# A change to a kernel

A Trainium2 kernel in raw Bass. Each change is traced through the code before it is run; then its result is given, and at the end why.

## The inputs

From the reference program:

~~~python
kernel_name = 'mk_lm_tower_d2_tok_ids512_r4_9d9d85'
~~~

The reference program's inputs, by name, type and shape:

~~~text
x: int32 [8, 256]
L0_tok_embed: float32 [8000, 128]
L0_tok_Wq: float32 [4, 128, 128]
L0_tok_bq: float32 [4, 128]
L0_tok_Wk: float32 [4, 128, 128]
L0_tok_bk: float32 [4, 128]
L0_tok_Wv: float32 [4, 128, 128]
L0_tok_bv: float32 [4, 128]
L0_tok_Wo: float32 [4, 128, 128]
L0_tok_bo: float32 [4, 128]
L0_tok_W1: float32 [4, 128, 512]
L0_tok_b1: float32 [4, 512]
L0_tok_W2: float32 [4, 512, 128]
L0_tok_b2: float32 [4, 128]
L0_tok_g1: float32 [4, 128]
L0_tok_be1: float32 [4, 128]
L0_tok_g2: float32 [4, 128]
L0_tok_be2: float32 [4, 128]
L0_tok_gf: float32 [128]
L0_tok_bf: float32 [128]
L0_attn_norm_gamma: float32 [128]
L0_attn_norm_beta: float32 [128]
L0_attn_w_qkv: float32 [128, 48]
L0_attn_w_out: float32 [16, 128]
L0_attn_b_out: float32 [128]
L0_attn_w_conv: float32 [1, 1, 33, 1]
L0_ffn_pin_w: float32 [256, 128]
L0_ffn_pin_b: float32 [128]
L0_ffn_router_w: float32 [128, 8]
L0_ffn_router_b: float32 [8]
L0_ffn_w1: float32 [8, 128, 512]
L0_ffn_b1: float32 [8, 512]
L0_ffn_w2: float32 [8, 512, 128]
L0_ffn_b2: float32 [8, 128]
L0_ffn_pout_w: float32 [128, 256]
L0_ffn_pout_b: float32 [256]
L0_ffn_ln_g: float32 [128]
L0_ffn_ln_b: float32 [128]
L1_attn_Wq: float32 [8, 128, 128]
L1_attn_bq: float32 [8, 128]
L1_attn_Wk: float32 [8, 128, 128]
L1_attn_bk: float32 [8, 128]
L1_attn_Wv: float32 [8, 128, 128]
L1_attn_bv: float32 [8, 128]
L1_attn_Wo: float32 [1024, 128]
L1_ffn_r_w1: float32 [128, 32]
L1_ffn_r_b1: float32 [32]
L1_ffn_r_w2: float32 [32, 3]
L1_ffn_r_b2: float32 [3]
L1_ffn_wq0: float32 [128, 128]
L1_ffn_wk0: float32 [128, 128]
L1_ffn_wv0: float32 [128, 128]
L1_ffn_wo0: float32 [128, 128]
L1_ffn_wq1: float32 [128, 128]
L1_ffn_wk1: float32 [128, 64]
L1_ffn_wv1: float32 [128, 64]
L1_ffn_wo1: float32 [128, 128]
L1_ffn_wq2: float32 [128, 128]
L1_ffn_wk2: float32 [128, 16]
L1_ffn_wv2: float32 [128, 16]
L1_ffn_wo2: float32 [128, 128]
~~~

## The kernel

This version passes the check below. Parts that the changes do not touch are left out, as marked.

~~~python
from contextlib import ExitStack
import concourse.bass as bass
from concourse import mybir
class Names:
    pass
F32 = mybir.dt.float32
BF16 = mybir.dt.bfloat16
I32 = mybir.dt.int32
ACT = mybir.ActivationFunctionType
ALU = mybir.AluOpType
AX = mybir.AxisListType
P = 128
B, S, D = 8, 256, 128
TOK = B * S
TILES = TOK // P
PAIRS = B // 2
PW = 2 * S
H, DK = 8, 16
SLOT = 32
EPS = 1e-5
LAYERS = 4
VOCAB = 8000
QPARTS = (0, 0, 0, 1, 1, 2)
KPARTS = (0, 1, 2, 0, 1, 0)
NG = len(QPARTS)
MROW = NG * DK
class Link:
    def __init__(self, eng, sem):
        self.eng, self.sem, self.n = eng, sem, 0
    def mark(self, ins):
        ins.then_inc(self.sem, 1)
        self.n += 1
        return self.n
    def wait(self, n=None):
        self.eng.wait_ge(self.sem, self.n if n is None else n)
    def step(self, ins):
        self.mark(ins)
        self.wait()
def bank_turns(order, uses):
    turns, n = {}, 0
    for item in order:
        for key in uses(item):
            turns[key] = (n % 2, n // 2)
            n += 1
    return turns
def step_items(b, ffn, first, last):
    end, pairs = (B, PAIRS) if last else (3 * B, 3 * PAIRS)
    extra = {u: [] for u in range(8)}
    if b % 2 == 0 and b // 2 + 2 < pairs:
        extra[5 if ffn else 0].append(("A", b // 2 + 2))
        extra[6 if ffn else 1].append(("V", b // 2 + 2))
    if b + 1 < end:
        extra[1].append(("MT", b + 1))
        extra[3].append(("ML", b + 1))
    if not (first and b < 1) and b - 1 < end:
        extra[2].append(("T1", b - 1))
        extra[4].append(("T2", b - 1))
    g = b // 2 - 1
    if b % 2 == 0 and not (first and g < 0) and g < pairs:
        extra[6].append(("C1", g))
    if ffn and b % 2 == 0 and not (first and g < 1) and g - 1 < pairs:
        extra[1].insert(0, ("N", "C4", g - 1))
        extra[3].append(("C5", g - 1))
    g = (b - 3) // 2
    if ffn and b % 2 == 1 and not (first and g < 0) and g < pairs:
        extra[0].append(("N", "C1", g))
        extra[3].append(("C2", g))
        for c, u in enumerate((4, 5, 6, 6)):
            extra[u].append(("C3", g, c))
        extra[7].append(("C4", g))
    items = []
    for u in range(8):
        if b < end:
            items.append(("S", b, u))
            if b + 2 < end:
                items.append(("M", b + 2, u))
            if u % 2 == 1 and u >= 3:
                items.append(("AV", b, u // 2 - 1))
        items += extra[u]
    if b < end:
        items += [("AV", b, 3), ("O", b)]
    return items
TURN_AT = 4
def layer_start(ffn, steps):
    order = [("A", 0), ("V", 0), ("A", 1), ("V", 1)]
    order += [("M", 0, u) for u in range(8)] + [("MT", 0), ("ML", 0)]
    order += [("M", 1, u) for u in range(8)]
    return order + [x for b in range(steps) for x in step_items(b, ffn, True, not ffn)]
def layer_turn():
    return [x for b in range(TURN_AT, TURN_AT + B) for x in step_items(b, True, False, False)]
def layer_end():
    return [x for b in range(TURN_AT, B + 3) for x in step_items(b, True, False, True)]
def bank_uses(item):
    kind, at = item[0], item[1]
    if kind == "A":
        return [("Aq", at), ("Ak", at)]
    if kind == "C3":
        return [item]
    if kind in ("V", "MT", "T1", "T2", "C1", "C2", "C4", "C5"):
        return [(kind, at)]
    return []
def emit_stages(nc, m, w, sem, ffn, order, out_dram=None):
    turn = bank_turns(order, bank_uses)
    at_turn = {v: k for k, v in turn.items()}
    index, made = {}, {}
    for item in order:
        kind = item[:2] if item[0] == "N" else item[0]
        index[item] = made.get(kind, 0)
        made[kind] = index[item] + 1
    norms = [x for x in order if x[0] in ("C1", "C4")]
    ln_index = {key: n for n, key in enumerate(norms)}
    applied = {(x[1], x[2]): n for n, x in enumerate(y for y in order if y[0] == "N")}
    slot = {"C1": 0, "C4": 1}
    turned = {"C1": "C2", "C4": "C5"}
    parity = {}
    for item in order:
        if item[0] == "MT":
            parity[item] = sum(1 for x in parity if x[1] % 2 == item[1] % 2)
    halves = [(0, PW, 0)] if ffn else [(0, S, 0), (S, S, 1)]
    def lin(key):
        return m.lin[turn[key][0]]
    def bank_ready(eng, key):
        if key in turn:
            bank, n = turn[key]
            eng.wait_ge(sem["lin_ready"][bank], n + 1)
    def done(eng, name, key, each=1, more=0):
        if key in index:
            eng.wait_ge(sem[name], each * (index[key] + 1) - more)
    def read_out(key):
        kind, at = key[0], key[1]
        if kind == "Aq":
            return sem["q_ready"], 4 * index[("A", at)] + 2
        if kind == "Ak":
            return sem["q_ready"], 4 * index[("A", at)] + 4
        if kind == "V":
            return sem["v_ready"], index[("V", at)] + 1
        if kind == "C3":
            return (sem["hid_dve"] if key[2] % 2 else sem["hid_act"]), index[key] // 2 + 1
        if kind in ("C1", "C4") and ffn:
            return sem["sum_ready"], ln_index[(kind, at)] + 1
        return {"MT": sem["mrow_sb"], "T1": sem["otok_ready"], "T2": sem["oT_ready"], "C1": sem["out_ready"],
                "C2": sem["x1T_ready"], "C5": sem["xT_ready"]}[kind], index[(kind, at)] + 1
    def bank_free(eng, key):
        bank, n = turn[key]
        if n:
            eng.wait_ge(*read_out(at_turn[(bank, n - 1)]))
    with nc.Block() as block:
        @block.sync
        def _(sp):
            stored = [0]
            def pack(g, t):
                sp.wait_ge(sem["split_done"], 2 * index[("A", g)] + t + 1)
                cols = slice((g % PAIRS) * PW, (g % PAIRS + 1) * PW)
                sp.dma_start(m.scratch[t, :, :, cols].rearrange("a p n -> p a n"), m.parts[:, t, g % 2]
                             ).then_inc(sem["parts_stored"], 16)
                stored[0] += 16
                sp.wait_ge(sem["parts_stored"], stored[0])
                if t == 0:
                    done(sp, "av_done", ("AV", 2 * (g - PAIRS) + 1, 3))
                for i, part in enumerate(KPARTS if t else QPARTS):
                    sp.dma_start(m.packed[i * DK:(i + 1) * DK, t, g % PAIRS],
                                 m.scratch[t, part, :, cols].rearrange("(h d) n -> d h n", h=H)
                                 ).then_inc(sem["packed"][g % PAIRS], 16)
            if ffn:
                w.load_first(sp)
            for item in order:
                kind, at = item[0], item[1]
                if kind == "A":
                    pack(at, 0)
                    pack(at, 1)
                elif kind == "C1" and not ffn:
                    sp.wait_ge(sem["out_ready"], index[item] + 1)
                    sp.dma_start(out_dram[at], m.rbuf[:, at % 2]).then_inc(sem["stored"][at % 2], 16)
                elif kind == "C4" and at == PAIRS - 1 and ("C1", PAIRS) in index:
                    bank_ready(sp, ("C4", at))
                    w.load_products(sp)
                    sp.wait_ge(sem["res_x"], index[("N", "C4", at)] + 1)
                    sp.wait_ge(sem["xT_ready"], index[("C5", at)] + 1)
                    w.load_vectors(sp)
            if not ffn:
                for i in range(2):
                    sp.wait_ge(sem["stored"][i], 16 * (PAIRS // 2))
            for item in order:
                if item[0] == "A":
                    sp.wait_ge(sem["packed"][item[1] % PAIRS], 16 * 2 * NG)
            for i in range(2):
                n = sum(1 for x in parity if x[1] % 2 == i)
                if n:
                    sp.wait_ge(sem["mrow"][i], 16 * n)
            if ffn:
                for name, n in w.loading:
                    sp.wait_ge(sem[name], 16 * n)
        @block.tensor
        def _(pe):
            def use(key):
                bank_free(pe, key)
                return lin(key)
            def filled(key, ins):
                ins.then_inc(sem["lin_ready"][turn[key][0]], 1)
            for item in order:
                kind, at = item[0], item[1]
                if kind == "A":
                    g = at % PAIRS
                    if at == w.first_pair:
                        pe.wait_ge(sem["w_proj"], 16)
                    if not ffn:
                        pe.wait_ge(sem["weights_chosen"], at + 1)
                    done(pe, "xT_ready", ("C5", at - PAIRS))
                    for key, wt in ((("Aq", at), w.q), (("Ak", at), w.k)):
                        bank = use(key)
                        for c0, cn, hb in halves:
                            ins = pe.matmul(bank[:, c0:c0 + cn], wt(2 * g + hb),
                                            m.xT[:, g * PW + c0:g * PW + c0 + cn], start=True, stop=True)
                        filled(key, ins)
                elif kind == "V":
                    g = at % PAIRS
                    bank = use(("V", at))
                    for i in range(4):
                        ins = pe.matmul(bank[:, i * P:(i + 1) * P], m.xT[:, g * PW + i * P:g * PW + (i + 1) * P],
                                        w.v(2 * g + i // 2), start=True, stop=True)
                    filled(("V", at), ins)
                elif kind == "M":
                    b, u = at, item[2]
                    g, n, qt = b // 2, index[item], u // 4
                    c = (b % 2) * S
                    if u == 0 and ("A", g) in index:
                        pe.wait_ge(sem["packed"][g % PAIRS], 16 * 2 * NG)
                    if n >= 3:
                        pe.wait_ge(sem["max_taken"], n - 2)
                    for i in range(2):
                        h = 2 * (u % 4) + i
                        ins = pe.matmul(m.mbank[:, n % 3, i * S:(i + 1) * S],
                                        m.packed[0:MROW, 0, g % PAIRS, h, c + qt * P:c + (qt + 1) * P],
                                        m.packed[0:MROW, 1, g % PAIRS, h, c:c + S], start=True, stop=True)
                    ins.then_inc(sem["max_scores"], 1)
                elif kind == "MT":
                    key = ("MT", at)
                    bank = use(key).bitcast(BF16)
                    if ("M", at, 7) in index:
                        pe.wait_ge(sem["mparts_done"], index[("M", at, 7)] // 8 + 1)
                    for qt in range(2):
                        ins = pe.transpose(bank[0:3 * H, qt * P:(qt + 1) * P], m.mparts[:, at % 2, qt, :],
                                           m.identb[:, :])
                    filled(key, ins)
                elif kind == "S":
                    b, u = at, item[2]
                    g, n = b // 2, index[item]
                    hq, kt, hp = u // 4, (u // 2) % 2, u % 2
                    c = (b % 2) * S
                    if u == 0 and ("MT", b) in parity:
                        pe.wait_ge(sem["mrow"][b % 2], 16 * (parity[("MT", b)] + 1))
                    if n >= 2:
                        pe.wait_ge(sem["probs_ready"], n - 1)
                    for i in range(2):
                        h = 4 * hq + 2 * hp + i
                        ins = pe.matmul(m.sbank[:, n % 2, i * S:(i + 1) * S],
                                        m.packed[0:MROW + 3, 1, g % PAIRS, h, c + kt * P:c + (kt + 1) * P],
                                        m.packed[0:MROW + 3, 0, g % PAIRS, h, c:c + S], start=True, stop=True)
                    ins.then_inc(sem["scores_ready"], 1)
                elif kind == "AV":
                    b, j = at, item[2]
                    hq, kt = j // 2, j % 2
                    n = index[("S", b, 2 * j)]
                    pe.wait_ge(sem["probs_ready"], n + 2)
                    if j == 0:
                        done(pe, "v_ready", ("V", b // 2))
                        done(pe, "o_copied", ("O", b - 1))
                    for i in range(4):
                        ins = pe.matmul(m.obank[SLOT * i:SLOT * (i + 1), hq * S:(hq + 1) * S],
                                        m.v[:, (2 * b + kt) % TILES, 4 * hq + i, :],
                                        m.probs[:, (n + i // 2) % 6, (i % 2) * S:(i % 2 + 1) * S],
                                        start=(kt == 0), stop=(kt == 1))
                    ins.then_inc(sem["av_done"], 1)
                elif kind == "T1":
                    key = ("T1", at)
                    bank = use(key)
                    done(pe, "o_copied", ("O", at))
                    for qt in range(2):
                        for hq in range(2):
# ... lines 280 to 325 left out
        def _(act):
            chain = Link(act, sem["act_chain"])
            for item in order:
                kind, at = item[0], item[1]
                if kind == "A":
                    g = at
                    if g == w.first_pair:
                        act.wait_ge(sem["w_vec"], 16)
                        chain.step(act.mul(m.bq4[:, :], w.bq, DK ** -0.5))
                    for t, key in enumerate((("Aq", g), ("Ak", g))):
                        bank_ready(act, key)
                        done(act, "split_done", ("A", g - 2), 2, 1 - t)
                        done(act, "parts_stored", ("A", g - 2), 32, 16 * (1 - t))
                        scale = DK ** -0.5 if t == 0 else 1.0
                        bias = (m.bq4[:, 0:1] if t == 0 else w.bk) if ffn else 0.0
                        fn = ACT.Identity if ffn else ACT.Copy
                        act.activation(m.qf[:, t, g % 2], lin(key)[:, :], fn, bias=bias, scale=scale
                                       ).then_inc(sem["q_ready"], 1)
# ... lines 344 to 398 left out
        def _(dve):
            chain = Link(dve, sem["dve_chain"])
            if not ffn:
                w.choose(dve, chain, 0)
            def norm(key):
# ... lines 404 to 422 left out
            def apply(kind, at):
                k = slot[kind]
                if (kind, at) in ln_index:
                    dve.wait_ge(sem["rstd_ready"], ln_index[(kind, at)] + 1)
                bank_ready(dve, (turned[kind], at - 1))
                done(dve, "res_x1" if kind == "C1" else "res_x", ("N", kind, at - 1))
                for i in range(4):
                    ins = dve.tensor_scalar(m.xhat[:, k, i, :], m.rbuf[:, k, i, :], m.mv[:, k, i, 0:1],
                                            m.rstd[:, k, i:i + 1], ALU.subtract, ALU.mult)
                ins.then_inc(sem["xhat_ready"], 1)
            for item in order:
# ... lines 434 to 441 left out
                elif kind == "V":
                    if not ffn and at + 1 < PAIRS:
                        w.choose(dve, chain, at + 1)
                    key = ("V", at)
# ... lines 446 to 450 left out
                    src = lin(key)[:, :].rearrange("p (a h d) -> p a h d", a=4, h=H)
                    if ffn:
                        for i in range(4):
                            ins = dve.tensor_tensor(out[:, i], src[:, i], w.bv_bc.rearrange("p (h d) -> p h d", h=H), ALU.add)
# ... lines 455 to 475 left out
                elif kind == "T1":
# ... lines 477 to 481 left out
                    dve.tensor_tensor(m.otok[:, at % 2].rearrange("p q (h d) -> p (q h) d", h=H), src[:, :, 0:DK],
                                      m.recip[:, at % 2].unsqueeze(2).broadcast_to([P, 2 * H, DK]), ALU.mult
                                      ).then_inc(sem["otok_ready"], 1)
                elif kind == "C1" and not ffn:
                    key = ("C1", at)
                    bank_ready(dve, key)
# ... lines 488 to 505 left out
        def _(pool):
            chain = Link(pool, sem["pool_chain"])
            for item in order:
                kind, at = item[0], item[1]
                if kind == "A":
# ... lines 511 to 519 left out
                    if ffn:
# ... lines 521 to 523 left out
                        R = m.R[:, 4 * (g % PAIRS):4 * (g % PAIRS) + 4, :]
                        pool.tensor_tensor(R, R, bc4(w.bo_bc), ALU.add).then_inc(sem["res_bo"], 1)
                elif ffn and kind in ("C1", "C4"):
                    n, k = ln_index[(kind, at)], slot[kind]
                    pool.wait_ge(sem["stats_ready"], n + 1)
# ... lines 529 to 534 left out
                elif kind == "N":
                    kind, at = item[1:]
                    R = m.R[:, 4 * (at % PAIRS):4 * (at % PAIRS) + 4, :]
# ... lines 538 to 544 left out
NORM_SEMS = ("stats_ready rstd_ready xhat_ready h_ready lin_ready0 lin_ready1 xT_ready bias_added sum_ready loaded loaded_ahead dve_chain "
             "pool_chain").split()
def emit_norms(nc, m, sem, kinds, res=None, final=None, affine=None, turn=True):
    items = [(k, step - 2 * lag) for step in range(PAIRS + 2 * len(kinds)) for lag, k in enumerate(kinds)
             if 0 <= step - 2 * lag < PAIRS]
    index = {item: n for n, item in enumerate(items)}
    group = lambda buf, g: buf[:, 4 * g:4 * g + 4, :]
    source = {"F": m.R, "G": m.X, "X": m.R, "N": m.X}
# ... lines 553 to 555 left out
    with nc.Block() as block:
        @block.sync
        def _(sp):
            for dst, src in m.loads:
                sp.dma_start(dst, src).then_inc(sem["loaded"], 16)
            for dst, src in m.loads_ahead:
                sp.dma_start(dst, src).then_inc(sem["loaded_ahead"], 16)
            if m.loads_ahead:
                sp.wait_ge(sem["loaded_ahead"], 16 * len(m.loads_ahead))
        @block.vector
        def _(dve):
            chain = Link(dve, sem["dve_chain"])
            def finish(n):
                k, g = items[n]
                if k == "X" and res is not None:
                    dve.wait_ge(sem["xhat_ready"], n + 1)
# ... lines 572 to 574 left out
                T, R = group(m.T, g), group(m.R, g)
# ... lines 576 to 580 left out
                else:
                    dve.wait_ge(sem["bias_added"], g + 1)
                    dve.tensor_tensor(R, R, T, ALU.add).then_inc(sem["h_ready"], 1)
            for n, (k, g) in enumerate(items):
                if k == "X" and len(kinds) > 1:
                    dve.wait_ge(sem["h_ready"], g + 1)
# ... lines 587 to 598 left out
                if n:
                    finish(n - 1)
            finish(len(items) - 1)
        @block.gpsimd
        def _(pool):
            chain = Link(pool, sem["pool_chain"])
            pool.wait_ge(sem["loaded"], 16 * len(m.loads))
            def add_bias(g):
                pool.tensor_tensor(group(m.R, g), group(m.R, g), bc4(final[1]), ALU.add).then_inc(sem["bias_added"], 1)
            for n, (k, g) in enumerate(items):
# ... lines 609 to 616 left out
                if k == last and res is not None and res != "x":
                    R = group(m.R, g)
# ... lines 619 to 621 left out
        def _(pe):
            for g in range(PAIRS if turn else 0):
                pe.wait_ge(sem["xhat_ready"], index[(last, g)] + 1)
                if g >= 2:
                    pe.wait_ge(sem["xT_ready"], g - 1)
                for i in range(4):
                    ins = pe.transpose(m.bank[g % 2][:, i * P:(i + 1) * P], group(dest[last], g)[:, i], m.ident[:, :])
                ins.then_inc(sem["lin_ready0"], 1)
        @block.scalar
        def _(act):
            act.wait_ge(sem["loaded"], 16 * len(m.loads))
            def turn_out(g):
                act.wait_ge(sem["lin_ready0"], g + 1)
                out = m.xT[:, g * PW:(g + 1) * PW]
                if affine:
                    act.activation(out, m.bank[g % 2][:, :], ACT.Identity, scale=affine[0], bias=affine[1]
                                   ).then_inc(sem["xT_ready"], 1)
                else:
                    act.activation(out, m.bank[g % 2][:, :], ACT.Copy).then_inc(sem["xT_ready"], 1)
            for n, (k, g) in enumerate(items):
                act.wait_ge(sem["rstd_ready"], n + 1)
                if k == "N" and "F" in kinds:
# ... lines 644 to 652 left out
NYS_SEMS = ("loaded sums_ready toeplitz_loaded qk_ready qk_copied v_ready v_copied landmarks_ready sims_ready shifted exps a_ready "
            "turned turned_copied a3v_ready a3v_copied row_max all_max scaled z_step z_act z_dve w_ready w_copied "
            "outT_ready outT_copied y_ready y_added consts dve_chain pool_chain act_chain").split()
LM = 64
LG = S // LM
PINV_ITERS = 6
KSIZE = 33
def nystrom(nc, m, t, sem, settle, banks, stack):
    def sb(name, shape, dt=F32):
        return stack.enter_context(nc.sbuf_tensor(name, shape, dt))
# ... lines 663 to 682 left out
    with nc.Block() as block:
        @block.sync
        def _(sp):
            sp.wait_ge(sem["consts"], 1)
            for i in range(2):
                sp.dma_start(wout[i * DK:(i + 1) * DK, i, :], t.all["L0_attn_w_out"]).then_inc(sem["loaded"], 16)
            sp.dma_start(toep[:, :, :], t.taps).then_inc(sem["toeplitz_loaded"], 16)
# ... lines 690 to 728 left out
            def product(bank, left, right, hf, sem_inc=None):
                for g in (2 * hf, 2 * hf + 1):
                    ins = pe.matmul(banks[:, bank, (g % 2) * P:(g % 2 + 1) * P], left[:, g, :], right[:, g, :],
                                    start=True, stop=True)
                return ins
# ... lines 734 to 798 left out
        def _(act):
            for g in range(PAIRS):
                for i, (dst, scale) in enumerate(((qT, DK ** -0.5), (kT, 1.0))):
                    act.wait_ge(sem["qk_ready"], 2 * g + i + 1)
                    act.activation(dst[:, g * PW:(g + 1) * PW], banks[0:DK, i, :], ACT.Copy, scale=scale
                                   ).then_inc(sem["qk_copied"], 1)
            act.wait_ge(sem["v_ready"], 1)
            act.activation(v[:, :, :, :, :].rearrange("p a b c d -> p (a b c d)"), banks[:, 2, 0:TILES * DK], ACT.Copy
                           ).then_inc(sem["v_copied"], 1)
            for n, a in enumerate((a2[:, :, :], a3[:, :, :], a1[:, :, :, :, :])):
                act.wait_ge(sem["shifted"], n + 1)
                act.activation(a, a, ACT.Exp).then_inc(sem["exps"], 1)
            act.wait_ge(sem["turned"], 1)
            act.activation(a2T[:, :, :].rearrange("p g n -> p (g n)"), banks[:, 3, :], ACT.Copy).then_inc(sem["turned_copied"], 1)
            def copy_half(dst, hf, n):
                act.wait_ge(sem["z_step"], n)
                act.activation(dst[:, 2 * hf:2 * hf + 2, :].rearrange("p g n -> p (g n)"), banks[:, 2 * hf + 1, 0:2 * P],
                               ACT.Copy).then_inc(sem["z_act"], 1)
# ... lines 817 to 842 left out
        def _(pool):
            pool.memset(a2D[:, :, :], 0.0)
            pool.memset(wv[:, :, :], 0.0)
            pool.memset(wout[:, :, :], 0.0).then_inc(sem["consts"], 1)
            pool.wait_ge(sem["row_max"], 1)
            pool.partition_all_reduce(allmax[:, 0:2], rowcol[:, 8:10], P, bass.bass_isa.ReduceOp.max).then_inc(sem["all_max"], 1)
            for n in (1, 2):
                src, dst, c, G = views[n]
                pool.wait_ge(sem["exps"], n + 1)
                pool.wait_ge(sem["sums_ready"], n)
                pool.tensor_tensor(dst, dst, sums[:, c:c + G].unsqueeze(2).broadcast_to(list(dst.shape)), ALU.mult
                                   ).then_inc(sem["a_ready"], 1)
        @block.vector
        def _(dve):
            chain = Link(dve, sem["dve_chain"])
            for i, c in enumerate((7.0, 15.0, 3.25)):
                ins = dve.tensor_scalar(eyes[:, i, :], m.ident[:, :], c, None, ALU.mult)
            chain.step(ins)
# ... lines 861 to 864 left out
            def shift(n):
                src, dst, c, G = views[n]
                dve.wait_ge(sem["sims_ready"], n + 1)
                chain.step(dve.tensor_reduce(mx[:, c:c + G], src, AX.X, ALU.max))
                dve.tensor_tensor(dst, src, mx[:, c:c + G].unsqueeze(2).broadcast_to(list(dst.shape)), ALU.subtract
                                  ).then_inc(sem["shifted"], 1)
            def sum_up(n):
                src, dst, c, G = views[n]
                dve.wait_ge(sem["exps"], n + 1)
                chain.step(dve.tensor_reduce(sums[:, c:c + G], dst, AX.X, ALU.add))
                return dve.reciprocal(sums[:, c:c + G], sums[:, c:c + G])
# ... lines 876 to 915 left out
            for g in range(PAIRS):
                dve.wait_ge(sem["y_ready"], g + 1)
                for kt in range(2):
                    R = m.R[:, 4 * g:4 * g + 4, :].rearrange("p (b k) d -> p k b d", k=2)[:, kt]
# ... lines 920 to 923 left out
MOE_SEMS = ("loaded fwd_loaded rf_ready rf_copied h_psum hT_ready logits_ready chosen weights_exp gates_ready gates_turned gates_copied "
            "bias_ready bias_added experts_loaded w2_odd up_ready hid_ready down_ready down_added irf_ready irf_copied ot_ready ot_copied "
            "dve_chain pool_chain act_chain").split()
EXPERTS = 8
FREQ = S // 2 + 1
MT_ = B * P
MTOK = MT_ + B
MTILES = B + 1
CHUNKS = ((0, PW), (PW, PW), (2 * PW, B))
def frequency_experts(nc, m, t, sem, settle, banks, stack):
    def sb(name, shape, dt=F32):
        return stack.enter_context(nc.sbuf_tensor(name, shape, dt))
# ... lines 936 to 950 left out
    def up_weights(j, expert):
        return ((w1[:, j, :], t.all["L0_ffn_w1"][expert].rearrange("a p n -> (a p) n")),
                (b1[:, j, :], t.all["ffn_b1"][expert].rearrange("a p n -> (a p) n")))
    def w2_weights(j, expert):
        return w2[:, j], t.all["L0_ffn_w2"][expert].rearrange("a (c p) n -> p (a c) n", p=P)
    with nc.Block() as block:
# ... lines 957 to 971 left out
        def _(pe):
# ... lines 973 to 981 left out
            pe.wait_ge(sem["loaded"], 16 * 10)
            for c, (c0, cn) in enumerate(CHUNKS):
                for r in range(2):
                    ins = pe.matmul(banks[:, 2 + c, 0:cn], pin[:, r, :], xf[:, r, c0:c0 + cn], start=(r == 0), stop=(r == 1))
# ... lines 986 to 1003 left out
        def _(act):
# ... lines 1005 to 1009 left out
            act.wait_ge(sem["loaded"], 16 * 10)
            for c, (c0, cn) in enumerate(CHUNKS):
                act.wait_ge(sem["h_psum"], c + 1)
                act.activation(hT[:, c0:c0 + cn], banks[:, 2 + c, 0:cn], ACT.Identity, bias=cols[:, 0:1]
# ... lines 1014 to 1020 left out
        def _(pool):
            pool.memset(hT[:, MTOK:], 0.0).then_inc(sem["hT_ready"], 1)
        @block.vector
        def _(dve):
# ... lines 1025 to 1029 left out
            chain.step(dve.tensor_tensor(lg[:, :, :], banks[:, 5, 0:MTILES * EXPERTS].rearrange("p (i e) -> p i e", e=EXPERTS),
                                         every(rb[:, 0, :]), ALU.add))
            for k, oh in enumerate((oh1, oh2)):
                chain.step(dve.tensor_reduce(top[:, k, :], lg[:, :, :], AX.X, ALU.max))
                chain.step(dve.tensor_tensor(key[:, :, :], lg[:, :, :], wide(top[:, k, :]), ALU.is_equal))
# ... lines 1035 to 1053 left out
    def one(expert):
        return bass.ds(expert, 1)
# ... lines 1056 to 1058 left out
            def _(sp):
                sp.dma_start(*w2_weights(1, one(odd))).then_inc(sem["w2_odd"], 16)
                if ahead is not None:
                    for j in range(2):
                        sp.wait_ge(sem["hid_ready"], 9 * (j + 1))
                        for dst, src in up_weights(j, one(ahead[j])):
                            sp.dma_start(dst, src).then_inc(sem["experts_loaded"], 16)
                    sp.wait_ge(sem["down_ready"], 3)
                    sp.dma_start(*w2_weights(0, one(ahead[0]))).then_inc(sem["experts_loaded"], 16)
                    sp.wait_ge(sem["experts_loaded"], 16 * 5)
                sp.wait_ge(sem["w2_odd"], 16)
# ... lines 1070 to 1085 left out
                def down(j):
                    pe.wait_ge(sem["hid_ready"], 9 * (j + 1))
                    for i in range(MTILES):
                        n = 3 * j + i // 4
                        if i % 4 == 0 and n >= 2:
                            pe.wait_ge(sem["down_added"], n - 1)
                        rows = P if i < B else B
                        out = banks[0:rows, 4 + n % 2, (i % 4) * P:(i % 4 + 1) * P]
                        for c in range(4):
                            ins = pe.matmul(out, hid[:, j, c, i * P:i * P + rows], w2[:, j, c, :], start=(c == 0), stop=(c == 3))
                        if i % 4 == 3 or i == B:
                            ins.then_inc(sem["down_ready"], 1)
# ... lines 1098 to 1140 left out
            def out_proj(b):
                pe.wait_ge(sem["irf_copied"], b + 1)
                if b % 2 == 0 and b >= 4:
                    pe.wait_ge(sem["ot_copied"], b // 2 - 1)
                for kt in range(2):
                    o = banks[:, 2 + (b // 2) % 2, ((b % 2) * 2 + kt) * P:((b % 2) * 2 + kt + 1) * P]
                    for r in range(2):
                        pe.matmul(o, yT[:, b % 2, r * S + kt * P:r * S + (kt + 1) * P], pout[:, r, :], start=(r == 0), stop=False)
                    ins = pe.matmul(o, ramp[:, kt * P:(kt + 1) * P], poutb[:, :], start=False, stop=True)
                if b % 2:
                    ins.then_inc(sem["ot_ready"], 1)
# ... lines 1152 to 1161 left out
        def _(act):
            for b in range(B):
                act.wait_ge(sem["irf_ready"], b + 1)
                if b >= 2 and b % 2 == 0:
                    act.wait_ge(sem["ot_ready"], b // 2)
                act.activation(yT[:, b % 2, :], banks[:, b % 2, :], ACT.Copy).then_inc(sem["irf_copied"], 1)
        @block.vector
        def _(dve):
            for g in range(PAIRS):
                dve.wait_ge(sem["ot_ready"], g + 1)
                dve.tensor_copy(m.X[:, 4 * g:4 * g + 4, :].rearrange("p i d -> p (i d)"), banks[:, 2 + g % 2, :]
                                ).then_inc(sem["ot_copied"], 1)
    settle()
def moe_constants():
# ... lines 1176 to 1185 left out
    arrays = {"fwd": fwd.reshape(2, P, 2 * FREQ).transpose(1, 0, 2), "inv": np.concatenate([cos[:-1], sin[:-1]], axis=1),
              "inv8": inv8, "ramp": np.stack([cos.sum(0), sin.sum(0)])}
    return {k: np.ascontiguousarray(v.astype(np.float32)) for k, v in arrays.items()}
WIDE_SEMS = ("heads_loaded vo_copied lin_ready0 lin_ready1 q_ready v_ready sc_ready max_ready "
             "exp_ready turned0 turned1 turned_dve turned_act av_ready added rows_ready dve_chain pool_chain act_chain").split()
WH = 8
TR = 2
HEAD_LOADS = 4
def head_loads(t, m, j, head):
    return ((m.l1_wqk[:, j], t.all["l1_qk"][head].rearrange("a p i n -> (a p) i n")),
            (m.l1_cols[:, j, :], t.all["l1_cols"][head].rearrange("a p i -> (a p) i")),
            (m.l1_wvT[:, j], t.all["l1_vT"][head].rearrange("a p n -> (a p) n")),
            (m.l1_wo[:, j], t.all["l1_o"][head].rearrange("a p n -> (a p) n")))
def wide_attention(nc, m, t, sem, settle, banks, stack, last_loads):
    def sb(name, shape, dt=F32):
        return stack.enter_context(nc.sbuf_tensor(name, shape, dt))
# ... lines 1202 to 1209 left out
    def project_items(j):
        return [("VO", j)] + [("P", j, g, i) for g in range(PAIRS) for i in range(3)]
# ... lines 1212 to 1214 left out
    for n in range(len(units) + 2):
        if n < len(units):
            order.append(("SC", n))
        if 1 <= n <= len(units):
            order.append(("T", n - 1))
        if n >= 2:
            order.append(("AV", n - 2))
        for _ in range(2):
            if later and n >= 1:
                order.append(later.pop(0))
    assert not later
    uses = [x for x in order if x[0] in ("VO", "P")]
    turn = {key: (n % 2, n // 2) for n, key in enumerate(uses)}
    at_turn = {v: k for k, v in turn.items()}
    sc, tr, av, lin = banks[:, 0:2, :], banks[:, 2:4, :], banks[:, 4:6, :], banks[:, 6:8, :]
    def turn_of_heads(next_heads):
        def read_out(key):
            if key[0] == "VO":
                return sem["vo_copied"], 2 * key[1] + 2
            j, g, i = key[1:]
            return (sem["v_ready"], 4 * j + g + 1) if i == 2 else (sem["q_ready"], 8 * j + 2 * g + i + 1)
        def ready(eng, key):
            eng.wait_ge(sem["lin_ready0"] if turn[key][0] == 0 else sem["lin_ready1"], turn[key][1] + 1)
        with nc.Block() as block:
            @block.sync
            def _(sp):
                if next_heads is not None:
                    for j in range(2):
                        sp.wait_ge(sem["q_ready"], 8 * (j + 1))
                        sp.wait_ge(sem["vo_copied"], 2 * j + 2)
                        for dst, src in head_loads(t, m, j, next_heads[j]):
                            sp.dma_start(dst, src).then_inc(sem["heads_loaded"], 16)
                    sp.wait_ge(sem["heads_loaded"], 16 * 2 * HEAD_LOADS)
                else:
                    for dst, src in last_loads:
                        sp.dma_start(dst, src).then_inc(sem["heads_loaded"], 16)
                    sp.wait_ge(sem["heads_loaded"], 16 * len(last_loads))
            @block.gpsimd
            def _(pool):
                if next_heads is None:
                    pool.memset(m.packed[MROW:MROW + 3, 1, :, :, :], 1.0)
            @block.tensor
            def _(pe):
                def use(key):
                    bank, n = turn[key]
                    if n:
                        pe.wait_ge(*read_out(at_turn[(bank, n - 1)]))
                    return lin[:, bank, :]
                def filled(key, ins):
                    ins.then_inc(sem["lin_ready0"] if turn[key][0] == 0 else sem["lin_ready1"], 1)
# ... lines 1265 to 1352 left out
            def _(dve):
                chain = Link(dve, sem["dve_chain"])
                for item in order:
# ... lines 1356 to 1374 left out
                    elif item[0] == "AV":
# ... lines 1376 to 1384 left out
                        for qt in range(2):
                            R = m.R[:, 2 * b + qt, :]
# ... lines 1387 to 1393 left out
ROUTE_SEMS = "mean_ready r1_ready r1_copied r2_ready hot_ready spread_ready weights_chosen route_chain".split()
OPTIONS = 3
RH = 32
def route_memory(nc, t, stack):
    r = Names()
    def sb(name, shape):
        return stack.enter_context(nc.sbuf_tensor(name, shape, F32))
# ... lines 1401 to 1434 left out
        def _(act):
            act.activation(m.v[:, :, :, DK + 1:SLOT], m.ident[:, 0:1].unsqueeze(2).unsqueeze(3).broadcast_to([P, TILES, H, SLOT - DK - 1]),
                           ACT.Copy, scale=0.0)
            act.activation(m.v[:, :, :, DK:DK + 1], m.ident[:, 0:1].unsqueeze(2).unsqueeze(3).broadcast_to([P, TILES, H, 1]),
                           ACT.Copy, scale=0.0, bias=1.0)
        @block.tensor
        def _(pe):
            pe.wait_ge(sem["mean_ready"], 1)
            pe.matmul(banks[0:RH, 0, 0:B], rw1[:, :], mean[:, :], start=True, stop=True).then_inc(sem["r1_ready"], 1)
            pe.wait_ge(sem["r1_copied"], 1)
            pe.matmul(banks[0:B, 1, 0:OPTIONS], r1[:, :], rw2[:, :], start=True, stop=True).then_inc(sem["r2_ready"], 1)
            pe.wait_ge(sem["hot_ready"], 1)
            pe.matmul(banks[:, 2, 0:B * OPTIONS], ones[:, :], diag[:, :, :].rearrange("p b o -> p (b o)"), start=True, stop=True
                      ).then_inc(sem["spread_ready"], 1)
# ... lines 1449 to 1467 left out
def bc4(row):
    return row.unsqueeze(1).broadcast_to([P, 4, D])
def counters(nc, stack, names):
    made = [(n, stack.enter_context(nc.semaphore(n))) for n in names]
    first, last = made[0][1].num, made[-1][1].num
    assert last - first == len(made) - 1
    return dict(made), range(first, last + 1)
LAYER_SEMS = ("gathered0 gathered1 gathered2 gathered3 w_proj w_rest w_vec w_bc w_rows lin_ready0 lin_ready1 q_ready second_part split_done parts_stored packed0 packed1 packed2 packed3 "
# ... lines 1476 to 1478 left out
def build(nc, t, out):
    with ExitStack() as stack:
        def sb(name, shape, dt=F32):
            return stack.enter_context(nc.sbuf_tensor(name, shape, dt))
# ... lines 1483 to 1491 left out
        def settle():
            nc.all_engine_barrier(sems_to_clear=all_sems)
# ... lines 1494 to 1498 left out
        banks = stack.enter_context(nc.psum_tensor("banks", [P, 8, PW], F32))
# ... lines 1500 to 1536 left out
def packed_memory(nc, stack, prefix):
    return stack.enter_context(nc.sbuf_tensor(prefix + "packed", [P, 2, PAIRS, H, PW], BF16))
def attention_memory(nc, m, banks, stack, prefix):
    def sb(name, shape, dt=F32):
        return stack.enter_context(nc.sbuf_tensor(prefix + name, shape, dt))
# ... lines 1542 to 1548 left out
    m.scratch = nc.dram_tensor(prefix + "qk_parts", [2, 3, P, TOK], BF16)
    m.max_scratch = nc.dram_tensor(prefix + "max_parts", [2, 3, H, S], BF16)
# ... lines 1551 to 1560 left out
def tok_transformer(nc, m, t, sem, settle, banks, stack):
    def sb(name, shape, dt=F32):
        return stack.enter_context(nc.sbuf_tensor(name, shape, dt))
# ... lines 1564 to 1578 left out
        def _(sp):
            sp.dma_start(ids[:, :], t.ids).then_inc(sem["w_vec"], 16)
            sp.dma_start(m.ident[:, :], t.ident).then_inc(sem["w_proj"], 16)
            sp.dma_start(pe_sb[:, :, :], t.positions.rearrange("(i p) d -> p i d", p=P)).then_inc(sem["w_bc"], 16)
# ... lines 1583 to 1607 left out
        def _(pool):
            pool.wait_ge(sem["q_ready"], 1)
            for i in range(TILES):
                pool.indirect_dma_start(m.R[:, i, :], None, t.embed,
                                        bass.IndirectOffsetOnAxis(ap=ids[:, i:i + 1], axis=0)
                                        ).then_inc(gathered[i // 4], 16)
        @block.tensor
        def _(pe):
            pe.wait_ge(sem["w_proj"], 16)
            for g in range(PAIRS):
                pe.wait_ge(sem["sum_ready"], g + 1)
                if g >= 2:
                    pe.wait_ge(sem["xT_ready"], g - 1)
                for i in range(4):
                    ins = pe.transpose(m.lin[g % 2][:, i * P:(i + 1) * P], m.R[:, 4 * g + i, :], m.ident[:, :])
                ins.then_inc(sem["lin_ready"][0], 1)
        @block.scalar
        def _(act):
            for g in range(PAIRS):
                act.wait_ge(sem["lin_ready"][0], g + 1)
                act.activation(m.xT[:, g * PW:(g + 1) * PW], m.lin[g % 2], ACT.Copy).then_inc(sem["xT_ready"], 1)
# ... lines 1629 to 1636 left out
        def load_projections(sp):
            sp.dma_start(wproj[:, 0:3, :], t.tok_proj[layer].rearrange("a p c n -> (a p) c n")[:, 0:3, :]
                         ).then_inc(sem["w_proj"], 16)
            sp.dma_start(vec[:, 0:2], t.tok_cols[layer].rearrange("a p n -> (a p) n")[:, 0:2]).then_inc(sem["w_vec"], 16)
            sp.dma_start(bc[:, 0:2, :], t.tok_rows[layer][:, 0:2, :].broadcast_to([P, 2, D])).then_inc(sem["w_bc"], 16)
        def load_products(sp):
            sp.dma_start(wproj[:, 3, :], t.tok_proj[layer].rearrange("a p c n -> (a p) c n")[:, 3, :]
                         ).then_inc(sem["w_rest"], 16)
            sp.dma_start(wff1[:, :], t.all["L0_tok_W1"][layer].rearrange("a p n -> (a p) n")).then_inc(sem["w_rest"], 16)
            sp.dma_start(wff2[:, :, :], t.all["L0_tok_W2"][layer].rearrange("a (c p) n -> p (a c) n", p=P)
                         ).then_inc(sem["w_rest"], 16)
        def load_vectors(sp):
            sp.dma_start(vec[:, 2:10], t.tok_cols[layer].rearrange("a p n -> (a p) n")[:, 2:10]).then_inc(sem["w_rows"], 16)
            sp.dma_start(bc[:, 2:7, :], t.tok_rows[layer][:, 2:7, :].broadcast_to([P, 5, D])).then_inc(sem["w_rows"], 16)
        return load_projections, load_products, load_vectors
    first_loads = loads_of(slice(0, 1))
    def load_all(sp):
        for load in first_loads:
            load(sp)
# ... lines 1656 to 1667 left out
_TOK_COLS = ("bq", "bk", "g1", "be1", "g2", "be2")
_TOK_ROWS = ("bv", "bo", "b2", "g1", "be1", "g2", "be2")
def shape_constants():
    import numpy as np
    import math
    pos = np.arange(S, dtype=np.float32)[:, None]
    div = np.exp(np.arange(0, D, 2, dtype=np.float32) * np.float32(-math.log(10000.0) / D)).astype(np.float32)
    ang = (pos * div).astype(np.float32)
    pe = np.zeros((S, D), np.float32)
    pe[:, 0::2], pe[:, 1::2] = np.sin(ang), np.cos(ang)
    return {"positions": pe, "ident": np.eye(P, dtype=np.float32)}
def kernel(**inputs):
# ... lines 1680 to 1682 left out
    nc = _bacc.Bacc("TRN2", target_bir_lowering=False, num_devices=1)
    arrays = {k: _np.array(v) for k, v in inputs.items() if k != "x"}
    arrays["ids"] = _np.ascontiguousarray(_np.asarray(inputs["x"]).reshape(TILES, P).T)
    tok = {k[7:]: v for k, v in arrays.items() if k.startswith("L0_tok_")}
    arrays["tok_proj"] = _np.stack([tok[n] for n in ("Wq", "Wk", "Wv", "Wo")], axis=2)
    arrays["tok_cols"] = _np.concatenate([_np.stack([tok[n] for n in _TOK_COLS], axis=2),
# ... lines 1689 to 1707 left out
    arrays["gqa_w"] = _np.stack([_np.concatenate([arrays[f"L1_ffn_wq{i}"], wide(arrays[f"L1_ffn_wk{i}"]),
                                                  wide(arrays[f"L1_ffn_wv{i}"]), arrays[f"L1_ffn_wo{i}"]], axis=1)
                                 for i in range(OPTIONS)], axis=1)
    arrays = {k: _np.ascontiguousarray(v) for k, v in arrays.items()}
    aps = {k: nc.dram_tensor("in_" + k, v.shape, mybir.dt.from_np(v.dtype), kind="ExternalInput").ap()
           for k, v in arrays.items()}
    t = Names()
    t.ids, t.ident, t.positions, t.embed = aps["ids"], aps["ident"], aps["positions"], aps["L0_tok_embed"]
    t.tok_proj, t.tok_cols, t.tok_rows = aps["tok_proj"], aps["tok_cols"], aps["tok_rows"]
    t.attn_rows, t.attn_cols, t.taps, t.all = aps["attn_rows"], aps["attn_cols"], aps["taps"], aps
    out = nc.dram_tensor("out", (B, S, D), F32, kind="ExternalOutput").ap()
    build(nc, t, out)
    r = _run(nc, [{"in_" + k: v for k, v in arrays.items()}], core_ids=[0])
    return r.results[0]["out"]
~~~

## The check

Each version is built for the chip and then run in the instruction-level simulator with its race detector on. The run must end, and the outputs must be finite and agree with the reference within bounds. A version can fail by a data race, a semaphore race, a deadlock, NaN or inf, wrong values, a read of memory that it has not written, or a refusal by the build. The simulator fills memory that was never written with NaN and refuses most reads of bytes that still belong to an earlier tile. The race detector takes semaphore waits and drains, with what follows from them, as order. Queue order serves between TensorE's matmuls and transposes, except in the row-tile case below; on another engine it does not order a compute instruction's write after an earlier compute instruction's read, whatever the distance. It also counts as data races, when nothing orders them, two engines on one PSUM bank and 32-partition quadrant, reads included; two matmuls from different row tiles of one tiling mode into one bank and quadrant; and two Pool instructions in which different Q7 cores both read or both write the same 16 partitions, the cores being counted from each operand's start partition. A wait on an engine's compute instruction covers its earlier compute instructions. Most reads of SBUF or PSUM bytes last written under another tensor's name are refused, padding included.

## Change 1, to the kernel above

~~~diff
--- before.py
+++ after.py
@@ -74,9 +74,9 @@
             items.append(("S", b, u))
             if b + 2 < end:
                 items.append(("M", b + 2, u))
+            items += extra[u]
             if u % 2 == 1 and u >= 3:
                 items.append(("AV", b, u // 2 - 1))
-        items += extra[u]
     if b < end:
         items += [("AV", b, 3), ("O", b)]
     return items
~~~

### Trace

1. The diff has one hunk, in `step_items`. `items += extra[u]` moves from after the `if b < end:` body to inside it, between `M` and `AV`. It touches the item lists that every engine walks in `emit_stages`, and so the turns on the two `lin` banks, the counts behind `sem["lin_ready"]`, `sem["stored"]` and others, and the place of `AV` on PE. No shape or space changes.

2. Order inside a step with `b < end`. Inside the loop over u, `AV` is added only at u = 3, 5, 7. At those places `extra` holds `ML` and `C5` (u=3), `A` (u=5, ffn), `C4` (u=7). So `C4` now precedes `AV(b,2)`, `A` precedes `AV(b,1)`, and `ML`/`C5` precede `AV(b,0)`. `bank_uses` returns nothing for `AV`, so the turns on `lin` keep their order here.

3. Can the moved `AV` close a cycle? `A(b//2+2)` at u=5 makes PE wait for `("C5", at - PAIRS)`, which is `C5(b//2-2)`, placed at u=3 of the same step. The sync queue waits for `("AV", 2*(g-PAIRS)+1, 3)`: with g = b//2+2 that is image b-3, three steps back. `C4(g)` needs the `C3` items at u=4..6. None of these needs the `AV` that is now behind them. The `probs` ring has 6 slots; the exp of unit n reuses the slot of n-6. For u=7 that is unit 1, read by `AV(b,0)` at u=3, and for unit 0 of the next step it is unit 2, read by `AV(b,1)` at u=5. Both stay ahead. The exp's own wait is in left-out lines. The reorder alone shows no cycle.

4. What happens when `b >= end`? The extras were formerly added at every u regardless. Now nothing in the loop runs for such b, and the last `if b < end:` adds nothing, so `step_items` returns an empty list. Where does b reach `end`?
 - `layer_start(True, ...)` and `layer_turn()`: last is False, end = 24, b at most 11 in the turn. Nothing is lost in the turn, and the first four steps lose nothing.
 - `layer_end()`: last is True, end = 8, b = 4..10. Steps 8, 9, 10 become empty.
 - `layer_start(False, steps)`: last = `not ffn` = True, end = 8. Steps from 8 on become empty.

5. Items lost in `layer_end`. Step 8: `T1(7)`, `T2(7)`, `C1(3)`, `("N","C4",2)`, `C5(2)`. Step 9: `("N","C1",3)`, `C2(3)`, four `C3`, `C4(3)`. Step 10: `("N","C4",3)`, `C5(3)`. Does this stall? Producers and consumers walk the same `order`, `done` guards with `key in index`, `bank_ready` with `key in turn`, and the final sync waits count `A` items, `parity` and `w.loading`. The `C4` branch of the sync queue needs `("C1", PAIRS)`, absent from this order anyway. So the printed lines do not stall; pair 3 misses its output projection and feed-forward, and `m.xT` keeps old data for pairs 2 and 3. These are finite but wrong values, carried on.

6. The attention without ffn. `C1(g)` is placed at even b with g = b//2-1: C1(0) at b=2, C1(1) at b=4, C1(2) at b=6, C1(3) at b=8. The last is now missing whatever `steps` is. The sync queue stores per item: `sp.dma_start(out_dram[at], m.rbuf[:, at % 2]).then_inc(sem["stored"][at % 2], 16)`. `stored[0]` gets 32 from pairs 0 and 2. `stored[1]` gets 16 from pair 1 only.

7. Is that count waited for as a constant? Yes: `for i in range(2): sp.wait_ge(sem["stored"][i], 16 * (PAIRS // 2))`, with PAIRS = 4, wants 32 on each. For i=1 the value stops at 16, and no other printed line increments it. The wait is never met, and the sync queue does not reach the end of the block.

8. Could something earlier stop it? The build indexes only items that exist in the order: `index[("S", b, 2*j)]` and `index[("A", at)]` are intact for the kept items. Left-out parts of `tok_transformer`, `norm` and `chosen_attention` cannot be judged. Buffers such as `m.R` and `m.xT` were written in earlier layers, so there the dropped items leave stale data rather than unwritten bytes. The mid-network wrong values would be compared only at the end of a run that does not end.

9. Weighing: wrong values arise first in `layer_end`, but they are seen only in the output. The shortfall on `stored[1]`, 16 against 32, is certain on every schedule and ends the run before any comparison. The forecast is a hang.

Verdict before the run: it deadlocks (chance of passing: 2 in 100).

### Result

The version deadlocked.

~~~text
DeadlockException: Deadlock detected!
simulate(): machine quiescent with 5 timeline(s) still parked — deadlock:
  The program has branches, so an instruction said to be still to come may never run.
  Core 0: SP is stuck at I-8405 (EventSemaphore, just after kernel.py:173): stored1 (Sem143) is 16 and must be >= 32. Everything found on this core that adds to it has run; SP I-8397 (DMACopy, kernel.py:173) is the last in program order.
  Core 0: DVE is stuck at I-9830 (EventSemaphore, just after kernel.py:482): barrier_Pool_Activation_PE_DVE_SP_release (Sem97) is 0 and must be >= 1. PL I-9835 (EventSemaphore, just before kernel.py:1493) would add 4, but comes 1 instruction after I-9834, where PL is stuck; 1 more instruction would add to it.
  Core 0: PL is stuck at I-9834 (EventSemaphore, just after kernel.py:517): barrier_Pool_Activation_PE_DVE_SP_gather (Sem96) is 3 and must be >= 4. SP I-9831 (Drain) would add 1, but comes 4 instructions after I-8405, where SP is stuck; 4 more instructions would add to it.
  Core 0: PE is stuck at I-9828 (EventSemaphore, just after kernel.py:269): barrier_Pool_Activation_PE_DVE_SP_release (Sem97) is 0 and must be >= 1. PL I-9835 (EventSemaphore, just before kernel.py:1493) would add 4, but comes 1 instruction after I-9834, where PL is stuck; 1 more instruction would add to it.
  ... the rest is left out
~~~

## Trying a fix

Steps 6 and 7 found it: `stored1` (Sem143) rests at 16, below 32, because `C1(3)` never enters the order; step 4 names the guard. A repair must emit extras when `b >= end` too; this one keeps them ahead of `AV`, so only `AV` stays guarded.

~~~diff
--- before.py
+++ after.py
@@ -75,7 +75,7 @@
             if b + 2 < end:
                 items.append(("M", b + 2, u))
-            items += extra[u]
-            if u % 2 == 1 and u >= 3:
-                items.append(("AV", b, u // 2 - 1))
+        items += extra[u]
+        if b < end and u % 2 == 1 and u >= 3:
+            items.append(("AV", b, u // 2 - 1))
     if b < end:
         items += [("AV", b, 3), ("O", b)]
~~~

Every extra is emitted again, so `C1(3)` brings `stored1` to 32 and the tail steps regain their items. The new risk is the order the hang hid: on PE, `C5`, `A`, `C3` or `C4` now precede an `AV`, and a left-out wait might have leaned on the old order. The printed waits go by `index` and `turn`, not position; the `AV` items that free the `probs` slots needed next remain ahead. A pass is likely. Chance of passing: 88 in 100.

The patched version passed the check.

The run confirms that restoring the dropped items ends the hang, and that `extra[u]` ahead of `AV` passes the check (the patched version was not run on a chip). The patch cures the fault: it keeps `extra[u]` ahead of `AV` and takes back only the guard on the extras. "only `AV` stays guarded" is false: `S` and `M` stay under `if b < end:` too. "The printed waits go by `index` and `turn`, not position" is too wide: the wait before `S` goes by `parity`, and others, such as the one on `sem["stored"][i]`, are constants. The forecast's worry over left-out waits was a guess, and no fault came of it.

## Why change 1 failed

The rule is the code's own: the increments follow the items in `order`, while the sync queue's last wait on `sem["stored"][i]` is the constant `16 * (PAIRS // 2)`. Before the change, `items += extra[u]` stood outside `if b < end:`, so the steps past `end` still drained the pipeline.

A chip would be harmed too: the awaited DMA is never issued, so the sync queue would wait until the timeout (not run).

The trace in hindsight. The trace's forecast of a hang was right; steps 4, 6 and 7 decided it. Step 2 is incomplete where it says "`extra` holds `ML` and `C5` (u=3), `A` (u=5, ffn)": u=3 also holds `("C2", g)` and u=5 also `("C3", g, 1)`, both at odd b with ffn. This does not touch the fault. Step 3 found no cycle in the reorder alone but left the exp's own wait open; the patched version keeps that reorder and passes. The wrong values that step 5 derives for `layer_end` were never compared, because the failing run did not end; the patched version restores those items as well.

To carry over. When a line that appends work items moves under a range guard in a software-pipelined order, list the items of the drain steps past the guard, and compare what remains with waits written as constants, such as `16 * (PAIRS // 2)`.
